# A change to a kernel

A Trainium2 kernel in Tile. Each change is traced through the code before it is run; then its result is given, and at the end why.

## The reference

~~~python
import numpy as np
import jax
import jax.numpy as jnp
def _softmax(x, axis=-1):
    return jax.nn.softmax(x, axis=axis)
def _gelu(x):
    return jax.nn.gelu(x, approximate=True)
def _silu(x):
    return jax.nn.silu(x)
def _sigmoid(x):
    return jax.nn.sigmoid(x)
def _layernorm(x, axis=-1, eps=1e-05):
    m = jnp.mean(x, axis=axis, keepdims=True)
    v = jnp.var(x, axis=axis, keepdims=True)
    return (x - m) / jnp.sqrt(v + eps)
def _scatter_add(tgt, idx, src, axis=0):
    return tgt.at[idx].add(src)
def _segment_sum(src, seg, n):
    return jax.ops.segment_sum(src, seg, n)
kernel_name = 'mk_cond_resid_d1_seqx_r2_bba3f0'
def setup_inputs(seed: int=0):
    np.random.seed(seed)
    _w = jnp.asarray
    def _rec_inputs():
        import jax
        import jax.numpy as jnp
        _rk = jax.random.key(seed)
        x = -0.000125 + 0.9999 * jax.random.normal(jax.random.fold_in(_rk, 1), (16, 512, 512), jnp.float32)
        _lenS = 512 - jax.random.randint(jax.random.fold_in(_rk, 7), (16,), 0, max(1, 512 // 4) + 1, jnp.int32)
        _lenS2 = 512 - jax.random.randint(jax.random.fold_in(_rk, 8), (16,), 0, max(1, 512 // 4) + 1, jnp.int32)
        cond_1024 = -0.00493535 + 1.00056 * jax.random.normal(jax.random.fold_in(_rk, 11), (16, 512), jnp.float32)
        return (x, cond_1024)
    x, cond_1024 = _rec_inputs()
    def _L0_cond_setup():
        import jax, jax.numpy as jnp
        import numpy as np
        import math
        N, T, D, H = (64, 256, 512, 512)
        key = jax.random.key(seed)
        k1, k2, k3, k4 = jax.random.split(key, 4)
        x = jax.random.normal(k1, (N, T, D), dtype=jnp.float32)
        h0 = jax.random.normal(k2, (N, H), dtype=jnp.float32)
        Wx = jax.random.normal(k3, (D, 4 * H), dtype=jnp.float32) / math.sqrt(D)
        Wh = jax.random.normal(k4, (H, 4 * H), dtype=jnp.float32) / math.sqrt(H)
        b = jnp.zeros((4 * H,), dtype=jnp.float32)
        return {'x': x, 'h0': h0, 'Wx': Wx, 'Wh': Wh, 'b': b}
    _L0_cond_all = _L0_cond_setup()
    _L0_cond_in = {k: v for k, v in _L0_cond_all.items() if k in ('Wx', 'Wh', 'b')}
    del _L0_cond_all
    return {'x': x, 'cond_1024': cond_1024, 'L0_cond_Wx': _L0_cond_in['Wx'], 'L0_cond_Wh': _L0_cond_in['Wh'], 'L0_cond_b': _L0_cond_in['b']}
def reference(x, cond_1024, L0_cond_Wx, L0_cond_Wh, L0_cond_b):
    import jax
    import jax.numpy as jnp
    def _L0_cond_ref(x, h0, Wx, Wh, b):
        import jax, jax.numpy as jnp
        import numpy as np
        import math
        N, T, D, H = (64, 256, 512, 512)
        Hdim = h0.shape[1]
        xW = jnp.einsum('ntd,dg->ntg', x, Wx) + b
        def step(carry, xw_t):
            prev_h, prev_c = carry
            a = xw_t + prev_h @ Wh
            i = jax.nn.sigmoid(a[:, :Hdim])
            f = jax.nn.sigmoid(a[:, Hdim:2 * Hdim])
            o = jax.nn.sigmoid(a[:, 2 * Hdim:3 * Hdim])
            g = jnp.tanh(a[:, 3 * Hdim:])
            next_c = f * prev_c + i * g
            next_h = o * jnp.tanh(next_c)
            return ((next_h, next_c), next_h)
        c0 = jnp.zeros_like(h0)
        _, hs = jax.lax.scan(step, (h0, c0), jnp.swapaxes(xW, 0, 1))
        return jnp.swapaxes(hs, 0, 1)
    x = x + _L0_cond_ref(x, cond_1024, L0_cond_Wx, L0_cond_Wh, L0_cond_b)
    return x
_drawn_inputs = setup_inputs
def setup_inputs(seed=0):
    import zlib
    import numpy as np
    out = dict(_drawn_inputs(seed))
    spreads = {'L0_cond_b': (0.0, 0.1)}
    factors = {}
    for name, (base, spread) in spreads.items():
        noise = np.random.default_rng([zlib.crc32(name.encode()), seed]).standard_normal(out[name].shape)
        drawn = base * np.exp(spread * noise) if base else spread * noise
        out[name] = jnp.asarray(drawn.astype(out[name].dtype))
    for name, factor in factors.items():
        out[name] = (out[name] * factor).astype(out[name].dtype)
    return out
~~~

## The kernel

This version passes the check below.

~~~python
from contextlib import ExitStack
import concourse.bass as bass
import concourse.tile as tile
from concourse import mybir
from concourse._compat import with_exitstack
FP = mybir.dt.float32
FR = mybir.dt.float32r
AF = mybir.ActivationFunctionType
ALU = mybir.AluOpType
PSUM = bass.MemoryType.PSUM
P = 128
Q = 32
TB = 8
XB = 8
@with_exitstack
def lstm_residual(ctx: ExitStack, tc: tile.TileContext, x, h0, wx, wh, b, out):
    nc = tc.nc
    N, T, D = x.shape
    H = h0.shape[1]
    NJ = H // P
    NK = D // P
    G = 4
    U = P // 2
    GU = G * U
    NB = T // TB
    NS = T // XB
    S2 = Q // N
    TP = TB // S2
    assert D == H and NJ * Q == P and TB * N == P and S2 * N == Q and T % XB == 0 and XB % TB == 0
    const = ctx.enter_context(tc.tile_pool(name="const", bufs=1))
    xsp = ctx.enter_context(tc.tile_pool(name="xsp", bufs=2))
    xtp = ctx.enter_context(tc.tile_pool(name="xtp", bufs=2))
    xwp = ctx.enter_context(tc.tile_pool(name="xwp", bufs=2))
    outp = ctx.enter_context(tc.tile_pool(name="outp", bufs=2))
    state = ctx.enter_context(tc.tile_pool(name="state", bufs=2))
    work = ctx.enter_context(tc.tile_pool(name="work", bufs=2))
    dram = ctx.enter_context(tc.tile_pool(name="dram", bufs=3, space=bass.MemoryType.DRAM))
    p_gate = ctx.enter_context(tc.tile_pool(name="p_gate", bufs=1, space=PSUM))
    p_xw = ctx.enter_context(tc.tile_pool(name="p_xw", bufs=2, space=PSUM))
    wxh = const.tile([P, NK, NJ, G * P], FR, tag="wxh", name="wxh")
    wxl = const.tile([P, NK, NJ, G * P], FR, tag="wxl", name="wxl")
    wh_sb = const.tile([P, NK, 2, NJ, GU], FP, tag="wh", name="wh_sb")
    b_sb = const.tile([P, NJ, G * P], FP, tag="b", name="b_sb")
    xs = {}
    def load_xs(s):
        xs[s] = xsp.tile([P, XB // S2, P], FP, tag="xs", name=f"xs_{s}")
        for j in range(NJ):
            for r in range(S2):
                p0 = j * Q + r * N
                nc.sync.dma_start(
                    out=xs[s][p0 : p0 + N],
                    in_=x[:, s * XB + r : (s + 1) * XB : S2, j * P : (j + 1) * P],
                )
    xr = [const.tile([P, XB, P], FP, tag=f"xr{i}", name=f"xr{i}") for i in range(2)]
    def load_xr(s):
        for j in range(NJ):
            nc.sync.dma_start(
                out=xr[s % 2][j * Q : j * Q + N],
                in_=x[:, s * XB : (s + 1) * XB, j * P : (j + 1) * P],
            )
    xwn = [const.tile([P, TB, 2, GU], FP, tag=f"xwn{i}", name=f"xwn{i}") for i in range(2)]
    load_xs(0)
    def load_w(w, c):
        st = xwp.tile([P, G * H], FP, tag="xwt", name=f"st_{w.tensor.name}_{c}")
        for j in range(NJ):
            eng = (nc.sync, nc.scalar)[j % 2]
            eng.dma_start(
                out=st[j * Q : (j + 1) * Q], in_=w[j * P + c * Q : j * P + (c + 1) * Q]
            )
        return st.rearrange("p (g a u) -> p g a u", g=G, u=U)
    for c in range(NK):
        src = load_w(wx, c)
        dh = wxh[:, c].rearrange("p j (h g u) -> p g (j h) u", h=2, g=G)
        dl = wxl[:, c].rearrange("p j (h g u) -> p g (j h) u", h=2, g=G)
        nc.scalar.copy(dh, src)
        nc.vector.tensor_tensor(dl, src, dh, ALU.subtract)
    for c in range(NK):
        src = load_w(wh, c).rearrange("p g (j h) u -> p h g j u", h=2)
        for h in range(2):
            nc.vector.tensor_copy(wh_sb[:, c, h].rearrange("p j (g u) -> p g j u", g=G), src[:, h])
    bv = b.rearrange("(o g a u) -> o g a u", o=1, g=G, u=U)
    for g in range(G):
        nc.scalar.dma_start(
            out=b_sb.rearrange("p j (h g u) -> p g (j h) u", h=2, g=G)[:, g],
            in_=bv[:, g].to_broadcast([P, 2 * NJ, U]),
        )
    for i in range(2):
        nc.vector.memset(xr[i], 0.0)
        nc.vector.memset(xwn[i], 0.0)
    load_xr(0)
    hst = state.tile([P, P], FP, tag="h", name="h_init")
    nc.vector.memset(hst, 0.0)
    for j in range(NJ):
        nc.scalar.dma_start(out=hst[j * Q : j * Q + N], in_=h0[:, j * P : (j + 1) * P])
    cst = []
    for h in range(2):
        c0 = state.tile([P, U], FP, tag=f"c{h}", name=f"c_init{h}")
        nc.vector.memset(c0, 0.0)
        cst.append(c0)
    zero = const.tile([P, GU], FP, tag="zero", name="zero")
    nc.vector.memset(zero, 0.0)
    gates = [
        [p_gate.tile([P, GU], FP, tag=f"g{h}{i}", name=f"gates{h}{i}") for i in range(2)]
        for h in range(2)
    ]
    for h in range(2):
        for i in range(2):
            for j in range(NJ):
                nc.tensor.matmul(
                    gates[h][i][j * Q : (j + 1) * Q],
                    lhsT=zero[:, 0:Q],
                    rhs=zero,
                    start=True,
                    stop=True,
                )
    xT, xhi, xlo, xwt, xwd = {}, {}, {}, {}, {}
    pxw = [None]
    def split_x1(blk):
        xT[blk] = xtp.tile([P, NK, P], FP, tag="xT", name=f"xT_{blk}")
        nc.vector.transpose(
            xT[blk].rearrange("p c (t m) -> p t c m", m=Q),
            xs[blk].rearrange("p t (c u) -> p t c u", u=Q),
        )
        xhi[blk] = xtp.tile([P, NK, P], FR, tag="xhi", name=f"xhi_{blk}")
        nc.scalar.copy(xhi[blk], xT[blk])
    def split_x2(blk):
        xlo[blk] = xtp.tile([P, NK, P], FR, tag="xlo", name=f"xlo_{blk}")
        nc.vector.tensor_tensor(xlo[blk], xT[blk], xhi[blk], ALU.subtract)
    def project(blk, part):
        j, half = divmod(part, 2)
        if half == 0:
            pxw[0] = p_xw.tile([P, G * P], FP, tag="pxw", name=f"pxw_{blk}_{j}")
        prods = [(xhi[blk], wxh), (xhi[blk], wxl), (xlo[blk], wxh)]
        todo = [(c, i) for c in range(NK) for i in range(3)]
        n = len(todo)
        for m in range(half * n // 2, (half + 1) * n // 2):
            c, i = todo[m]
            a, w = prods[i]
            nc.tensor.matmul(
                pxw[0], lhsT=a[:, c], rhs=w[:, c, j], start=(m == 0), stop=(m == n - 1)
            )
        def evac(ps=pxw[0]):
            if j == 0:
                xwt[blk] = xwp.tile([P, NJ, G * P], FP, tag="xwt", name=f"xwt_{blk}")
            nc.vector.tensor_tensor(xwt[blk][:, j], ps, b_sb[:, j], ALU.add)
            if j == NJ - 1:
                xwd[blk] = dram.tile([TB, N, NJ, G * P], FP, tag="xwd", name=f"xwd_{blk}")
                nc.sync.dma_start(
                    out=xwd[blk].rearrange("t n j g -> (t n) j g"), in_=xwt[blk]
                )
        return evac if half == 1 else None
    def fetch(blk):
        for j in range(NJ):
            nc.sync.dma_start(
                out=xwn[blk % 2][j * Q : j * Q + N].rearrange("n t h g -> n t (h g)"),
                in_=xwd[blk].rearrange("t n j g -> j n t g")[j],
            )
    def seed(t, h):
        nc.scalar.copy(gates[h][t % 2], xwn[t // TB % 2][:, t % TB, h])
    def make_hT(hst, h, t):
        hT = state.tile([P, 2, Q], FP, tag=f"hT{h}", name=f"hT{h}_{t}")
        nc.vector.transpose(
            hT.rearrange("p c m -> p (c m)"), hst[:, h * U : (h + 1) * U]
        )
        return hT
    hT = [make_hT(hst, h, -1) for h in range(2)]
    load_xs(1)
    for blk in range(2):
        split_x1(blk)
        split_x2(blk)
        for part in range(TB):
            evac = project(blk, part)
            if evac is not None:
                evac()
        fetch(blk)
    load_xs(2)
    split_x1(2)
    split_x2(2)
    for t in range(2):
        for h in range(2):
            seed(t, h)
    def products(t, h, kh, hT):
        g = gates[h][t % 2]
        for cc in range(2):
            for j in range(NJ):
                nc.tensor.matmul(
                    g[j * Q : (j + 1) * Q],
                    lhsT=hT[kh][:, cc],
                    rhs=wh_sb[:, 2 * kh + cc, h, j],
                    start=False,
                    stop=(kh == 1 and cc == 1),
                    skip_group_check=True,
                )
    def gates_act(t, h):
        g = gates[h][t % 2]
        s_if = work.tile([P, 2 * U], FP, tag=f"s_if{h}", name=f"s_if{h}_{t}")
        nc.scalar.activation(s_if, g[:, 0 : 2 * U], AF.Sigmoid)
        t_g = work.tile([P, U], FP, tag=f"t_g{h}", name=f"t_g{h}_{t}")
        nc.scalar.activation(t_g, g[:, 3 * U : 4 * U], AF.Tanh)
        s_o = work.tile([P, U], FP, tag=f"s_o{h}", name=f"s_o{h}_{t}")
        nc.scalar.activation(s_o, g[:, 2 * U : 3 * U], AF.Sigmoid)
        return s_if, t_g, s_o
    def cell(t, h, s_if, t_g):
        fc = work.tile([P, U], FP, tag=f"fc{h}", name=f"fc{h}_{t}")
        nc.vector.tensor_tensor(fc, s_if[:, U : 2 * U], cst[h], ALU.mult)
        ig = work.tile([P, U], FP, tag=f"ig{h}", name=f"ig{h}_{t}")
        nc.vector.tensor_tensor(ig, s_if[:, 0:U], t_g, ALU.mult)
        cst[h] = state.tile([P, U], FP, tag=f"c{h}", name=f"c{h}_{t}")
        nc.vector.tensor_tensor(cst[h], fc, ig, ALU.add)
        t_c = work.tile([P, U], FP, tag=f"t_c{h}", name=f"t_c{h}_{t}")
        nc.scalar.activation(t_c, cst[h], AF.Tanh)
        return t_c
    ctx.enter_context(
        tc.manual_schedule(
            engines={mybir.EngineType.PE, mybir.EngineType.DVE, mybir.EngineType.Activation}
        )
    )
    ob = None
    for t in range(T):
        blk, ti = divmod(t, TB)
        nb = blk + 2
        if ti == 0 and blk + 3 < NB:
            load_xs(blk + 3)
        for kh, h in ((0, 0), (0, 1), (1, 0), (1, 1)):
            products(t, h, kh, hT)
        evac = project(nb, ti) if nb < NB else None
        hst = state.tile([P, P], FP, tag="h", name=f"h_{t}")
        hT = [None, None]
        def finish_h(h, s_o, t_c):
            nc.vector.tensor_tensor(hst[:, h * U : (h + 1) * U], s_o, t_c, ALU.mult)
            if t + 1 < T:
                hT[h] = make_hT(hst, h, t)
        acts = gates_act(t, 0)
        t_c = cell(t, 0, *acts[:2])
        s_o = acts[2]
        acts = gates_act(t, 1)
        finish_h(0, s_o, t_c)
        t_c = cell(t, 1, *acts[:2])
        finish_h(1, acts[2], t_c)
        if t + 2 < T:
            for h in range(2):
                seed(t + 2, h)
        if ti == 0:
            ob = outp.tile([P, XB, P], FP, tag="ob", name=f"ob_{t}")
        nc.vector.tensor_tensor(ob[:, ti], hst, xr[blk % 2][:, ti], ALU.add)
        if evac is not None:
            evac()
        if blk + 3 < NB:
            if ti == TB - 4:
                split_x1(blk + 3)
            if ti == TB - 2:
                split_x2(blk + 3)
        if ti == TB - 1 and nb < NB:
            fetch(nb)
        if ti == 0 and blk + 1 < NB:
            load_xr(blk + 1)
        if ti == TB - 1:
            for j in range(NJ):
                nc.sync.dma_start(
                    out=out[:, t + 1 - XB : t + 1, j * P : (j + 1) * P],
                    in_=ob[j * Q : j * Q + N],
                )
_INS = ["x", "cond_1024", "L0_cond_Wx", "L0_cond_Wh", "L0_cond_b"]
_OUTS = [((16, 512, 512), "float32")]
def kernel(**inputs):
    import numpy as _np
    import concourse.bacc as _bacc
    import concourse.tile as _tile
    from concourse import mybir as _mybir
    from concourse.bass_utils import run_bass_kernel_spmd as _run
    nc = _bacc.Bacc("TRN2", target_bir_lowering=False, num_devices=1)
    arrays, args = {}, []
    for name in _INS:
        a = _np.ascontiguousarray(inputs[name])
        arrays[f"in_{name}_dram"] = a
        args.append(nc.dram_tensor(f"in_{name}_dram", a.shape, _mybir.dt.from_np(a.dtype), kind="ExternalInput").ap())
    for i, (shape, dtype) in enumerate(_OUTS):
        dt = _mybir.dt.from_np(_np.dtype(dtype))
        args.append(nc.dram_tensor(f"out_{i}_dram", shape, dt, kind="ExternalOutput").ap())
    with _tile.TileContext(nc) as tc:
        lstm_residual(tc, *args)
    r = _run(nc, [arrays], core_ids=[0])
    got = tuple(r.results[0][f"out_{i}_dram"] for i in range(len(_OUTS)))
    return got[0]
~~~

## The check

Each version is built for the chip and then run in the instruction-level simulator with its race detector on. The run must end, and the outputs must be finite and agree with the reference within bounds. A version can fail by a data race, a semaphore race, a deadlock, NaN or inf, wrong values, a read of memory that it has not written, or a refusal by the build. The simulator fills memory that was never written with NaN and refuses most reads of bytes that still belong to an earlier tile. Tile gives a tile its slot at its first write; tiles of one tag take their slots in the order in which the code first writes them, while other ready work may be reordered; a deadlock over slots is found when the kernel is built.

## Change 1, to the kernel above

~~~diff
--- before.py
+++ after.py
@@ -11,6 +11,7 @@
 P = 128
 Q = 32
 TB = 8
+LA = 14
 XB = 8
 @with_exitstack
 def lstm_residual(ctx: ExitStack, tc: tile.TileContext, x, h0, wx, wh, b, out):
@@ -36,15 +37,36 @@
     work = ctx.enter_context(tc.tile_pool(name="work", bufs=2))
     dram = ctx.enter_context(tc.tile_pool(name="dram", bufs=3, space=bass.MemoryType.DRAM))
     p_gate = ctx.enter_context(tc.tile_pool(name="p_gate", bufs=1, space=PSUM))
-    p_xw = ctx.enter_context(tc.tile_pool(name="p_xw", bufs=2, space=PSUM))
-    wxh = const.tile([P, NK, NJ, G * P], FR, tag="wxh", name="wxh")
-    wxl = const.tile([P, NK, NJ, G * P], FR, tag="wxl", name="wxl")
-    wh_sb = const.tile([P, NK, 2, NJ, GU], FP, tag="wh", name="wh_sb")
-    b_sb = const.tile([P, NJ, G * P], FP, tag="b", name="b_sb")
+    p_xw = ctx.enter_context(tc.tile_pool(name="p_xw", bufs=NJ, space=PSUM))
+    ctx.enter_context(
+        tc.manual_schedule(
+            engines={
+                mybir.EngineType.PE,
+                mybir.EngineType.DVE,
+                mybir.EngineType.Activation,
+                mybir.EngineType.SP,
+            }
+        )
+    )
+    wxh = const.tile([P, NK, G * H], FR, tag="wxh", name="wxh")
+    wxl = const.tile([P, NK, G * H], FR, tag="wxl", name="wxl")
+    wh_sb = const.tile([P, NK, G * H], FP, tag="wh", name="wh_sb")
+    wxh_j = wxh.rearrange("p c (g j w) -> p c j g w", g=G, j=NJ)
+    wxl_j = wxl.rearrange("p c (g j w) -> p c j g w", g=G, j=NJ)
+    wh_j = wh_sb.rearrange("p c (g j h u) -> p c h j g u", g=G, j=NJ, h=2)
+    b_sb = const.tile([P, G * H], FP, tag="b", name="b_sb")
+    b_j = b_sb.rearrange("p (g j w) -> p j g w", g=G, j=NJ)
+    def load_w(dst, w, c, g0=0, g1=G, j0=0, j1=NJ):
+        f = slice(g0 * H, g1 * H)
+        nc.sync.dma_start(
+            out=dst[j0 * Q : j1 * Q, c, f],
+            in_=w.rearrange("(j c u) f -> c j u f", c=NK, u=Q)[c, j0:j1, :, f],
+        )
     xs = {}
-    def load_xs(s):
-        xs[s] = xsp.tile([P, XB // S2, P], FP, tag="xs", name=f"xs_{s}")
-        for j in range(NJ):
+    def load_xs(s, js=range(NJ)):
+        if s not in xs:
+            xs[s] = xsp.tile([P, XB // S2, P], FP, tag="xs", name=f"xs_{s}")
+        for j in js:
             for r in range(S2):
                 p0 = j * Q + r * N
                 nc.sync.dma_start(
@@ -58,63 +80,10 @@
                 out=xr[s % 2][j * Q : j * Q + N],
                 in_=x[:, s * XB : (s + 1) * XB, j * P : (j + 1) * P],
             )
-    xwn = [const.tile([P, TB, 2, GU], FP, tag=f"xwn{i}", name=f"xwn{i}") for i in range(2)]
-    load_xs(0)
-    def load_w(w, c):
-        st = xwp.tile([P, G * H], FP, tag="xwt", name=f"st_{w.tensor.name}_{c}")
-        for j in range(NJ):
-            eng = (nc.sync, nc.scalar)[j % 2]
-            eng.dma_start(
-                out=st[j * Q : (j + 1) * Q], in_=w[j * P + c * Q : j * P + (c + 1) * Q]
-            )
-        return st.rearrange("p (g a u) -> p g a u", g=G, u=U)
-    for c in range(NK):
-        src = load_w(wx, c)
-        dh = wxh[:, c].rearrange("p j (h g u) -> p g (j h) u", h=2, g=G)
-        dl = wxl[:, c].rearrange("p j (h g u) -> p g (j h) u", h=2, g=G)
-        nc.scalar.copy(dh, src)
-        nc.vector.tensor_tensor(dl, src, dh, ALU.subtract)
-    for c in range(NK):
-        src = load_w(wh, c).rearrange("p g (j h) u -> p h g j u", h=2)
-        for h in range(2):
-            nc.vector.tensor_copy(wh_sb[:, c, h].rearrange("p j (g u) -> p g j u", g=G), src[:, h])
-    bv = b.rearrange("(o g a u) -> o g a u", o=1, g=G, u=U)
-    for g in range(G):
-        nc.scalar.dma_start(
-            out=b_sb.rearrange("p j (h g u) -> p g (j h) u", h=2, g=G)[:, g],
-            in_=bv[:, g].to_broadcast([P, 2 * NJ, U]),
-        )
-    for i in range(2):
-        nc.vector.memset(xr[i], 0.0)
-        nc.vector.memset(xwn[i], 0.0)
-    load_xr(0)
-    hst = state.tile([P, P], FP, tag="h", name="h_init")
-    nc.vector.memset(hst, 0.0)
-    for j in range(NJ):
-        nc.scalar.dma_start(out=hst[j * Q : j * Q + N], in_=h0[:, j * P : (j + 1) * P])
-    cst = []
-    for h in range(2):
-        c0 = state.tile([P, U], FP, tag=f"c{h}", name=f"c_init{h}")
-        nc.vector.memset(c0, 0.0)
-        cst.append(c0)
-    zero = const.tile([P, GU], FP, tag="zero", name="zero")
-    nc.vector.memset(zero, 0.0)
-    gates = [
-        [p_gate.tile([P, GU], FP, tag=f"g{h}{i}", name=f"gates{h}{i}") for i in range(2)]
-        for h in range(2)
-    ]
-    for h in range(2):
-        for i in range(2):
-            for j in range(NJ):
-                nc.tensor.matmul(
-                    gates[h][i][j * Q : (j + 1) * Q],
-                    lhsT=zero[:, 0:Q],
-                    rhs=zero,
-                    start=True,
-                    stop=True,
-                )
+    xwn = [const.tile([P, TB, G * P], FP, tag=f"xwn{i}", name=f"xwn{i}") for i in range(2)]
     xT, xhi, xlo, xwt, xwd = {}, {}, {}, {}, {}
-    pxw = [None]
+    pxw = {}
+    prods = [(xhi, wxh_j), (xlo, wxh_j), (xhi, wxl_j)]
     def split_x1(blk):
         xT[blk] = xtp.tile([P, NK, P], FP, tag="xT", name=f"xT_{blk}")
         nc.vector.transpose(
@@ -126,56 +95,147 @@
     def split_x2(blk):
         xlo[blk] = xtp.tile([P, NK, P], FR, tag="xlo", name=f"xlo_{blk}")
         nc.vector.tensor_tensor(xlo[blk], xT[blk], xhi[blk], ALU.subtract)
+    def bank(blk, j):
+        pxw[j] = p_xw.tile([P, G * P], FP, tag="pxw", name=f"pxw_{blk}_{j}")
+    def product(blk, j, c, i):
+        a, w = prods[i]
+        nc.tensor.matmul(
+            pxw[j],
+            lhsT=a[blk][:, c],
+            rhs=w[:, c, j],
+            start=(c == 0 and i == 0),
+            stop=(c == NK - 1 and i == 2),
+        )
+    def add_bias(blk, j):
+        if j == 0:
+            xwt[blk] = xwp.tile([P, NJ, G * P], FP, tag="xwt", name=f"xwt_{blk}")
+            xwd[blk] = dram.tile([TB, N, NJ, G * P], FP, tag="xwd", name=f"xwd_{blk}")
+        nc.vector.tensor_tensor(
+            xwt[blk][:, j].rearrange("p (g w) -> p g w", g=G),
+            pxw[j].rearrange("p (g w) -> p g w", g=G),
+            b_j[:, j],
+            ALU.add,
+        )
     def project(blk, part):
         j, half = divmod(part, 2)
         if half == 0:
-            pxw[0] = p_xw.tile([P, G * P], FP, tag="pxw", name=f"pxw_{blk}_{j}")
-        prods = [(xhi[blk], wxh), (xhi[blk], wxl), (xlo[blk], wxh)]
+            bank(blk, j)
         todo = [(c, i) for c in range(NK) for i in range(3)]
         n = len(todo)
-        for m in range(half * n // 2, (half + 1) * n // 2):
-            c, i = todo[m]
-            a, w = prods[i]
-            nc.tensor.matmul(
-                pxw[0], lhsT=a[:, c], rhs=w[:, c, j], start=(m == 0), stop=(m == n - 1)
-            )
-        def evac(ps=pxw[0]):
-            if j == 0:
-                xwt[blk] = xwp.tile([P, NJ, G * P], FP, tag="xwt", name=f"xwt_{blk}")
-            nc.vector.tensor_tensor(xwt[blk][:, j], ps, b_sb[:, j], ALU.add)
-            if j == NJ - 1:
-                xwd[blk] = dram.tile([TB, N, NJ, G * P], FP, tag="xwd", name=f"xwd_{blk}")
-                nc.sync.dma_start(
-                    out=xwd[blk].rearrange("t n j g -> (t n) j g"), in_=xwt[blk]
-                )
-        return evac if half == 1 else None
-    def fetch(blk):
-        for j in range(NJ):
-            nc.sync.dma_start(
-                out=xwn[blk % 2][j * Q : j * Q + N].rearrange("n t h g -> n t (h g)"),
-                in_=xwd[blk].rearrange("t n j g -> j n t g")[j],
-            )
+        for c, i in todo[half * n // 2 : (half + 1) * n // 2]:
+            product(blk, j, c, i)
+    def put(blk, t0, t1, j0=0, j1=NJ):
+        nc.sync.dma_start(
+            out=xwd[blk].rearrange("t n j g -> (t n) j g")[t0 * N : t1 * N, j0:j1],
+            in_=xwt[blk][t0 * N : t1 * N, j0:j1],
+        )
+    def fetch(blk, t0, t1, j):
+        nc.sync.dma_start(
+            out=xwn[blk % 2][j * Q : j * Q + N, t0:t1],
+            in_=xwd[blk].rearrange("t n j g -> j n t g")[j, :, t0:t1],
+        )
     def seed(t, h):
-        nc.scalar.copy(gates[h][t % 2], xwn[t // TB % 2][:, t % TB, h])
+        nc.scalar.copy(
+            gates[h][t % 2].rearrange("p (g u) -> p g u", g=G),
+            xwn[t // TB % 2][:, t % TB].rearrange("p (g h u) -> p h g u", g=G, h=2)[:, h],
+        )
     def make_hT(hst, h, t):
         hT = state.tile([P, 2, Q], FP, tag=f"hT{h}", name=f"hT{h}_{t}")
         nc.vector.transpose(
             hT.rearrange("p c m -> p (c m)"), hst[:, h * U : (h + 1) * U]
         )
         return hT
-    hT = [make_hT(hst, h, -1) for h in range(2)]
-    load_xs(1)
-    for blk in range(2):
-        split_x1(blk)
-        split_x2(blk)
-        for part in range(TB):
-            evac = project(blk, part)
-            if evac is not None:
-                evac()
-        fetch(blk)
+    def ahead(blk, part):
+        if part % 2:
+            add_bias(blk, part // 2)
+        if part == TB - 2 and blk + 1 < NB:
+            split_x1(blk + 1)
+        if part == TB - 1 and blk + 1 < NB:
+            split_x2(blk + 1)
+        if part == TB - 1 and blk + 2 < NB:
+            load_xs(blk + 2)
+        if part == TB - 1:
+            put(blk, 0, TB)
+            for j in range(NJ):
+                fetch(blk, 0, TB, j)
+    ones = const.tile([1, P], FP, tag="ones", name="ones")
+    brow = xwp.tile([1, G * H], FP, tag="xwt", name="brow")
+    warm = const.tile([1, 1], FP, tag="warm", name="warm")
+    h_in = state.tile([P, P], FP, tag="h", name="h_in")
+    cst = [state.tile([P, U], FP, tag=f"c{h}", name=f"c_init{h}") for h in range(2)]
+    nc.vector.memset(ones, 1.0)
+    nc.vector.memset(h_in, 0.0)
+    for h in range(2):
+        nc.vector.memset(cst[h], 0.0)
+    for pad in xr + xwn:
+        nc.gpsimd.memset(pad, 0.0)
+    raw = wh_sb
+    nc.sync.dma_start(out=brow, in_=b.rearrange("(o f) -> o f", o=1))
+    load_xs(0, range(1))
+    load_w(raw, wx, 0)
+    load_xs(0, range(1, NJ))
+    load_w(raw, wx, 1)
+    load_w(raw, wx, 2, 0, G // 2)
+    load_w(raw, wx, 2, G // 2, G)
+    load_xs(1, range(NJ // 2))
+    load_w(raw, wx, 3, 0, G // 2)
+    load_w(raw, wx, 3, G // 2, G)
+    load_xs(1, range(NJ // 2, NJ))
+    banks = [p_gate.tile([P, H], FP, tag=f"g{i}", name=f"gates{i}") for i in range(G)]
+    gates = [[banks[2 * h + i][:, :GU] for i in range(2)] for h in range(2)]
+    nc.scalar.activation(warm, ones[:, 0:1], AF.Sigmoid)
+    for g in range(G):
+        nc.tensor.matmul(
+            banks[g], lhsT=ones, rhs=brow[:, g * H : (g + 1) * H], start=True, stop=True
+        )
+    def copy_bias(g):
+        nc.scalar.copy(b_sb[:, g * H : (g + 1) * H], banks[g])
+    raws = [(0, 0, G), (1, 0, G), (2, 0, 2), (2, 2, G), (3, 0, 2), (3, 2, G)]
+    def split_hi(c, g0, g1):
+        f = slice(g0 * H, g1 * H)
+        nc.scalar.copy(wxh[:, c, f], raw[:, c, f])
+    def split_lo(c, g0, g1):
+        f = slice(g0 * H, g1 * H)
+        nc.vector.tensor_tensor(wxl[:, c, f], raw[:, c, f], wxh[:, c, f], ALU.subtract)
+    split_hi(*raws[0])
+    split_x1(0)
+    split_lo(*raws[0])
+    split_x2(0)
+    for i, r in enumerate(raws[1:]):
+        if i < G:
+            copy_bias(i)
+        split_hi(*r)
+        split_lo(*r)
+    load_w(wh_sb, wh, 0)
+    for j in range(NJ):
+        nc.sync.dma_start(out=h_in[j * Q : j * Q + N], in_=h0[:, j * P : (j + 1) * P])
+    load_w(wh_sb, wh, 1)
+    load_w(wh_sb, wh, 2, j1=NJ - 1)
+    for j in range(NJ):
+        bank(0, j)
+    for c in range(NK):
+        for i in (0, 2, 1) if c == 0 else (0, 1, 2):
+            for j in range(NJ):
+                product(0, j, c, i)
+    split_x1(1)
+    split_x2(1)
+    for j in range(NJ):
+        add_bias(0, j)
+    hT = [make_hT(h_in, h, -1) for h in range(2)]
+    for j in range(NJ):
+        put(0, 0, TB // 2, j, j + 1)
+    for j in range(NJ):
+        fetch(0, 0, TB // 2, j)
+    load_w(wh_sb, wh, 2, j0=NJ - 1)
+    load_w(wh_sb, wh, 3)
+    load_xr(0)
+    put(0, TB // 2, TB)
     load_xs(2)
-    split_x1(2)
-    split_x2(2)
+    for j in range(NJ):
+        fetch(0, TB // 2, TB, j)
+    for part in range(LA - TB):
+        project(1, part)
+        ahead(1, part)
     for t in range(2):
         for h in range(2):
             seed(t, h)
@@ -186,7 +246,7 @@
                 nc.tensor.matmul(
                     g[j * Q : (j + 1) * Q],
                     lhsT=hT[kh][:, cc],
-                    rhs=wh_sb[:, 2 * kh + cc, h, j],
+                    rhs=wh_j[:, 2 * kh + cc, h, j],
                     start=False,
                     stop=(kh == 1 and cc == 1),
                     skip_group_check=True,
@@ -210,20 +270,14 @@
         t_c = work.tile([P, U], FP, tag=f"t_c{h}", name=f"t_c{h}_{t}")
         nc.scalar.activation(t_c, cst[h], AF.Tanh)
         return t_c
-    ctx.enter_context(
-        tc.manual_schedule(
-            engines={mybir.EngineType.PE, mybir.EngineType.DVE, mybir.EngineType.Activation}
-        )
-    )
     ob = None
     for t in range(T):
         blk, ti = divmod(t, TB)
-        nb = blk + 2
-        if ti == 0 and blk + 3 < NB:
-            load_xs(blk + 3)
+        nb, part = divmod(t + LA, TB)
         for kh, h in ((0, 0), (0, 1), (1, 0), (1, 1)):
             products(t, h, kh, hT)
-        evac = project(nb, ti) if nb < NB else None
+        if nb < NB:
+            project(nb, part)
         hst = state.tile([P, P], FP, tag="h", name=f"h_{t}")
         hT = [None, None]
         def finish_h(h, s_o, t_c):
@@ -243,15 +297,8 @@
         if ti == 0:
             ob = outp.tile([P, XB, P], FP, tag="ob", name=f"ob_{t}")
         nc.vector.tensor_tensor(ob[:, ti], hst, xr[blk % 2][:, ti], ALU.add)
-        if evac is not None:
-            evac()
-        if blk + 3 < NB:
-            if ti == TB - 4:
-                split_x1(blk + 3)
-            if ti == TB - 2:
-                split_x2(blk + 3)
-        if ti == TB - 1 and nb < NB:
-            fetch(nb)
+        if nb < NB:
+            ahead(nb, part)
         if ti == 0 and blk + 1 < NB:
             load_xr(blk + 1)
         if ti == TB - 1:
~~~

### Trace

1. The hunks in order.
- `LA = 14`: projection lead in steps.
- `p_xw` grows from 2 buffers to NJ=4. `manual_schedule` moves above the setup and adds SP.
- `wxh`, `wxl`, `wh_sb`, `b_sb` keep DRAM column order (g j w); views `wxh_j`, `wxl_j`, `wh_j`, `b_j` appear.
- `load_w` writes straight into a [P, NK, 2048] tile; `load_xs` takes a `js` range.
- `xwn` becomes [P, TB, 512]. Staging, `zero` and zeroing matmuls go.
- `product`, `add_bias`, `put`, `fetch`, `seed`, `ahead` are new or reshaped; `pxw` is keyed by j.
- Setup is rewritten: `ones`, `brow` (tag xwt), `warm`, `h_in`, Pool memsets, `raw = wh_sb`, four `banks`, block 0 over four open banks.
- The loop calls `project`/`ahead` at `divmod(t + LA, TB)`.

2. Space. PSUM: g0..g3 with one buffer each is 4 banks; `pxw` with 4 is 4 banks, each [128, 512] fp32 = 2 KiB. That is exactly 8. SBUF per partition: three weights 96 KiB, `b_sb` 8, `xr` 8, `xwn` 32, `ones` 0.5, small `warm`; xsp 4, xtp 12, xwp 16, outp 8, state 3, work 7. About 195 KiB, 13 below the 208 KiB usable.

3. Weight indices. `"(j c u) f -> c j u f"` puts DRAM row 128j+32c+u at partition 32j+u of slice c. The removed `w[j * P + c * Q : ...]` into `st[j * Q : ...]` did the same. The source has dims [j, 32, f] and the destination [32*nj, f]: equal element counts in equal order. Whether the builder insists on equal rank is not visible in the printed lines; the destination steps partitions in dim 0 only.

4. Gate columns. `wh_j` takes column 512g+128j+64h+u to [h, j, g, u]; a slice [P, g, u] streams 4*64=256 columns, matching a 256-column output. `wxh_j[:, c, j]` streams 4*128=512 into `pxw[j]`, so `pxw` holds (g w) with w=(h u). `add_bias` adds `b_j[:, j]`, [P, 4, 128], through matching views. `seed` reads (g h u) at h and writes (g u). `gates_act` then finds i at 0:U, f at U:2U, o at 2U:3U, g at 3U:4U, in agreement with the reference.

5. Without the zero matmuls, are the gate bits set? `nc.tensor.matmul(banks[g], lhsT=ones, rhs=brow[...], start=True, stop=True)` has M=128 and N=512. By the Trainium skill's PSUM page a first matmul clears its region and sets bits on what it writes, so all four quadrants and columns 0:256 are set. ScalarE's `seed` leaves bits alone, and `start=False` products accumulate onto it. The result is 1*b on every partition, which `copy_bias(i)` for i=0..3 evacuates; the loop has five trips, so all four run. `gates[h][i]` is bank 2h+i, four distinct banks.

6. `raw = wh_sb` is overwritten by Wh: can a load land before a split reads Wx? Every Wx load goes into slice c, and each is split by `split_hi` and `split_lo`. `load_w(wh_sb, wh, 0)` comes after all of those in code, on the same tile, so Tile records the write-after-read dependencies and SP waits. Slice 2 is filled by rows 0:96 and later 96:128; slice 3 whole. Both calls precede `products(0, ...)`, so every row is written first.

7. Block 0 order. For c=0 the order is i=0,2,1 with i=0 carrying start; later c run 0,1,2, and c=3,i=2 is last and carries stop. Four groups are open together, but in separate banks, so no start clears another's bits. With `prods` holding dicts, `a[blk]` finds `xhi[0]` and `xlo[0]` at call time; the three products are hi·hi, lo·hi, hi·lo as before.

8. Could SP's fixed order form a cycle? SP issues brow, xs_0, all Wx, xs_1, then Wh 0, 1 and part of 2. Those Wh loads wait on splits needing only Wx already issued and, between them on DVE and ACT, `split_x1(0)` needing xs_0, `split_x2(0)`, and `copy_bias` needing the bias matmuls and so brow, issued first. `h_in` waits only for an early memset. `put(0, ...)` waits on `add_bias(0, j)`, behind `split_x1(1)` on DVE, which needs xs_1, already issued. `make_hT` needs the h0 loads issued before. The remaining Wh rows come after the first fetches and nothing ahead on PE needs them. No wait points to a later SP entry.

9. Slots. Tag xwt: `brow` first, `xwt_0` second, `xwt_1` takes brow's slot after the four bias matmuls. xs_2 takes xs_0's slot after `split_x1(0)`. Tag h: `h_in`, `h_0`, then `h_1` after `make_hT(h_in)`. `pxw_1_0` waits for `add_bias(0,0)`, issued earlier on DVE and independent of it.

10. DRAM halves. `put(0,0,4,j,j+1)` writes rows 0:64 of column group j; `fetch(0,0,4,j)` reads t 0:4 of that group. The second put covers rows 64:128, all j, before its fetches. The fetches depend on the puts through the same DRAM tile, and that dependency gets a semaphore wait, which DMA queue order alone would not supply.

11. Main loop, first trips. Setup did `project(1, 0..5)` and add_bias j=0..2. t=0: divmod(14,8)=(1,6): second half of the schedule opens with `project(1,6)` and `split_x1(2)`, xs_2 loaded. t=1: part 7, `add_bias(1,3)`, `split_x2(2)`, `load_xs(3)` into xs_1's slot, put, fetch into `xwn[1]`. t=2: `project(2,0)`, with `xhi[2]` and `xlo[2]` both written. Block 1's first seed is at t=6.

12. Middle: t=9 fetches block 2 into `xwn[0]`; the last read there, `seed(7)`, was at t=5, and `seed(16)` comes at t=14. So neither an early overwrite nor a missing value arises. End: t=497 gives (63,7) and t=498 gives nb=64, skipped; `load_xs` stops at 63.

13. Padding rows. `nc.gpsimd.memset(pad, 0.0)` covers `xr` and `xwn`, SBUF only; DMAs into them are later writes of the same tiles. `h_in` and `cst` are memset on DVE. xs fills all 128 rows: 4*2*16. Nothing unwritten is read. `warm` reads `ones` after its memset.

14. Forecast. No fault was found. The riskiest access is Wh loaded over Wx in `wh_sb`; it is closed by `split_hi(*r)` and `split_lo(*r)` standing before `load_w(wh_sb, wh, 0)` on one tracked tile. What remains is the builder's acceptance of differing ranks in `load_w` and the matmul operands. The version is expected to pass.

Verdict before the run: it passes the check (chance of passing: 79 in 100).

### Result

The version passed the check.

## Why change 1 passed

A near version gave wrong values:

~~~text
output 0 (16, 512, 512): relative error 2.408e-01 (under 2e-2 is asked for); farthest at (1, 92, 308): 1.7694998979568481 for 0.25363022089004517
~~~

From that version to this one:

~~~diff
--- before.py
+++ after.py
@@ -182,9 +182,4 @@
     load_w(raw, wx, 3, G // 2, G)
     load_xs(1, range(NJ // 2, NJ))
-    load_w(wh_sb, wh, 0)
-    for j in range(NJ):
-        nc.sync.dma_start(out=h_in[j * Q : j * Q + N], in_=h0[:, j * P : (j + 1) * P])
-    load_w(wh_sb, wh, 1)
-    load_w(wh_sb, wh, 2, j1=NJ - 1)
     banks = [p_gate.tile([P, H], FP, tag=f"g{i}", name=f"gates{i}") for i in range(G)]
     gates = [[banks[2 * h + i][:, :GU] for i in range(2)] for h in range(2)]
@@ -212,4 +207,9 @@
         split_hi(*r)
         split_lo(*r)
+    load_w(wh_sb, wh, 0)
+    for j in range(NJ):
+        nc.sync.dma_start(out=h_in[j * Q : j * Q + N], in_=h0[:, j * P : (j + 1) * P])
+    load_w(wh_sb, wh, 1)
+    load_w(wh_sb, wh, 2, j1=NJ - 1)
     for j in range(NJ):
         bank(0, j)
~~~

The easiest place to break is `raw = wh_sb`: Wx is staged in the tile that later holds Wh. Tile takes dependencies from the order in which the code issues accesses, so a split reads whichever load was written last before it.

In this version `split_hi(*r)` and `split_lo(*r)` all stand before `load_w(wh_sb, wh, 0)`. Each Wh load is thus a write after those reads, and it waits.

The near version has the Wh loads ahead of the splits. Slices 0 and 1 whole, and partitions 0:96 of slice 2 (`j1=NJ - 1`), hold Wh when `split_hi` copies them. Only partitions 96:128 of slice 2 and all of slice 3 still hold Wx. So `wxh` and `wxl` are mostly splits of Wh, and x is projected with the wrong weights.

Every access stays ordered, which fits the message: finite values, relative error 2.408e-01, no race. The two hunks differ only in moving those loads (and the `h_in` loads between them), which ties the message to them. The deciding rule is the code's own statement order on one tracked tile; it comes from the code and Tile's dependency tracking. The kernel before change 1 staged both weights in `st`, apart from `wh_sb`, so the order could not matter there.

On a chip. No chip run of this version is shown, and a pass in the simulator leaves that open.

The trace in hindsight. Step 6 decided it: it asks whether a Wh load can land before a split reads Wx, and closes that with the order in code on the same tile. Step 14 names the same access as the riskiest, and the near version's run confirms the choice. Recounted: about 195 KiB of SBUF, 8 PSUM banks, five trips over `raws[1:]`, lead 14 giving (1,6) at t=0 and (63,7) at t=497. The pass settles the doubt left open in steps 3 and 14, the builder's acceptance of the differing ranks in `load_w` and of the matmul operands; that part had rested on unseen builder behaviour.

To carry over. When a change stages one input in the tile that will later hold another, check that every read of the first stands before the first load of the second in code order; Tile's dependencies follow that order and will keep a wrong one just as faithfully.
